# A change to a kernel

A Trainium2 kernel in raw Bass. Each change is traced through the code before it is run; then its result is given, and at the end why.

## The inputs

The reference program's inputs, by name, type and shape:

~~~text
x: float32 [12500, 128]
src: int32 [412500]
dst: int32 [412500]
edge_attr_64: float32 [412500, 64]
edge_weight: float32 [412500]
L0_gnn_W_msg_w: float32 [128, 192]
L0_gnn_W_msg_b: float32 [128]
L0_gnn_W_msg2_w: float32 [128, 128]
L0_gnn_W_msg2_b: float32 [128]
L0_gnn_W_apply_w: float32 [128, 256]
L0_gnn_W_apply_b: float32 [128]
L1_gnn_W_self: float32 [128, 128]
L1_gnn_b_self: float32 [128]
L1_gnn_W_nb: float32 [128, 128]
L1_gnn_b_nb: float32 [128]
L1_gnn_gamma: float32 [128]
L1_gnn_beta: float32 [128]
~~~

## The kernel

This version passes the check below. Parts that the changes do not touch are left out, as marked.

~~~python
import concourse.bass as bass
from concourse import mybir
from contextlib import ExitStack
F32 = mybir.dt.float32
BF16 = mybir.dt.bfloat16
I32 = mybir.dt.int32
ALU = mybir.AluOpType
ACT = mybir.ActivationFunctionType
AX = mybir.AxisListType
ds = bass.ds
P = 128
N = 12500
E = 412500
DE = 64
G = 4
T = -(-E // (P * G)) * G
EP = T * P
NG = T // G
NBODY = NG // 8
NPOOL = -(-NG // 8)
NPAIR = -(-NPOOL // 2)
NTF, NREST = divmod(N, P)
NBATCH = -(-(N + P) // (P * G))
NT = NBATCH * G
NP = NT * P
LEN = EP // P
PARTS = 8
FINAL = [min(T, (E - N + (c + 1) * G * P - 1) // P + 1) for c in range(NBATCH)]
X1_AT = -(-FINAL[0] // G) + 3
X0_AT = X1_AT + 2
LAST_BODIES = X1_AT // 8
BIG = 3.4028234e38
LN_EPS = 1e-5
NORM_EPS = 1e-9
FILLS = -(-T // 512)
NEAR, NEAR_AT_FIRST = 3, 8
WS = ["wn", "wa1", "w2", "wa2", "wself", "wnb"]
BS = ["b_msg", "b2", "b_apply", "b_self", "b_nb", "gamma", "beta"]
def gnn(nc, x, edge_t, src_ring, dst_halo, dst_tiles, tile_base, weight_flat, mats, we, rows, out):
    p_table = nc.dram_tensor("p_table", (NP, P), F32, kind="Internal").ap()
    h_table = nc.dram_tensor("h_table", (NP, P), F32, kind="Internal").ap()
    ht_rows = nc.dram_tensor("ht_rows", (NBATCH * P, G * P), F32, kind="Internal").ap()
    self_rows = nc.dram_tensor("self_rows", (NP, P), F32, kind="Internal").ap()
    coef_flat = [nc.dram_tensor(n, (EP,), F32, kind="Internal").ap() for n in ("inv_flat", "alpha_flat")]
    with ExitStack() as ctx:
        def sb(name, shape, dt=F32):
            return ctx.enter_context(nc.sbuf_tensor(name, shape, dt))
        def sem(name):
            return ctx.enter_context(nc.semaphore(name))
        acc = sb("acc", [P, NP])
        xq = sb("xq", [P, NT, P])
        work = sb("work", [P, (10 * G + T // P + 1) * P])
        dloc = sb("dloc", [P, T])
        coef = sb("coef", [P, T])
# ... lines 55 to 61 left out
        ident = sb("ident", [P, P])
# ... lines 63 to 66 left out
        zeroc = sb("zeroc", [P, 1])
# ... lines 68 to 79 left out
        def bias_rows(n):
            return bias3[:, bias_at[n]:bias_at[n] + 1, :].to_broadcast([P, G, P])
        def over4(n):
            return brow[:, BS.index(n):BS.index(n) + 1, :].to_broadcast([P, G, P])
        def four(ap):
            return ap.rearrange("p (t f) -> p t f", f=P)
        def flat(ap):
            return ap.rearrange("p t f -> p (t f)")
        def tiles(ap):
            return [ap[:, t * P:(t + 1) * P] for t in range(G)]
        def batch(c):
            return ds(c * (G * P), G * P)
        def q_rows(c):
            return xq[:, ds(c * G, G), :]
        def q_tile(c, t):
            return flat(xq[:, ds(c * G + t, 1), :])
        def u_tile(c, t):
            return acc[:, ds(c * (G * P) + t * P, P)]
        def of_tile(arr, c, t):
            return arr[:, ds(c * G + t, 1)]
        def scan_arrays(room):
            halo = room[:, 0:LEN + 2].bitcast(I32)
            eq = room[:, 3 * LEN + 2:3 * LEN + 2 + (LEN + 2) // 2].bitcast(BF16)[:, 0:LEN + 1]
            return halo, room[:, 0:LEN], room[:, LEN + 2:2 * LEN + 2], room[:, 2 * LEN + 2:3 * LEN + 2], eq
        cnt_arrays = scan_arrays(acc)
        soft_arrays = scan_arrays(flat(xq[:, :, :]))
        place = [work[:, 512 * n:512 * n + 512] for n in range(10)]
        stage = four(work[:, 10 * 512:])
        wgt = work[:, 10 * 512:10 * 512 + LEN]
        m1t_sb, m2_sb = place[6:8], place[8:10]
        ef_ring = [work[DE * n:DE * n + DE, 0:2048] for n in range(2)]
        ring4 = [rows_ring[:, 4 * n:4 * n + 4, :] for n in range(6)]
        normed0, ht0, p_out = ring4[0:2], [flat(r) for r in ring4[2:4]], [flat(r) for r in ring4[4:6]]
        rest, split = flat(rows_ring[:, 24:28, :]), flat(rows_ring[:, 28:30, :]).bitcast(BF16)
# ... lines 114 to 117 left out
        banks = [ctx.enter_context(nc.psum_tensor(f"bank{i}", [P, G * P], F32)) for i in range(8)]
        ps_z, ps_m1t, ps_m2, ps_agg = banks[0:2], banks[2:4], banks[4:6], banks[6:8]
# ... lines 120 to 122 left out
        wide = [onehot[:, :, :].rearrange("p n f -> p (n f)")[:, 0:768], *(work[:, 6144 + 768 * n:6912 + 768 * n] for n in range(3))]
        hot_slots.append([[slot[:, 384 * (j // 2) + 128 * (j % 2):384 * (j // 2) + 128 + 256 * (j % 2)] for j in range(G)] for slot in wide])
        names = """weights_loaded counts_in_loaded soft_in_loaded tile_arrays_loaded pad_zeroed constants_made
            vector_order pool_order pool_turns vector_turns
            rows_loaded bias_ready var0_ready root0_ready scale0_ready fourth0_ready limits0_made inverse_order normed0_ready normed0_turned ht0_ready p_in_psum p_ready
            ends_ready ends_turned ends_read carry_ready carry_turned carry_read
            less_max_ready exp_ready scalars_ready scalars_stored
            scalars_staged scalars_turned coef_filled sums_zeroed0 dloc_ready x_reloaded
            counts_made m1t_in_psum m1t_ready m2_in_psum m2_ready onehot0_ready sums0_in_psum sums0_added
            ht_loaded pre_in_psum pre_added x1_in_psum x1_added var1_ready root1_ready scale1_ready h2_ready sums_zeroed1
            h2_turned h2t_ready self_in_psum self_ready
            onehot1_ready sums1_in_psum sums1_added
            squares_ready norms_in_psum norm_root_ready nb_in_psum u_ready
            scalar_order unit_arg_ready unit_root_ready var2_ready root2_ready scale2_ready rows2_ready scaled_ready fin_ready""".split()
        S = {n: sem(n) for n in names}
# ... lines 138 to 144 left out
        def later(c, lag=1):
            return not isinstance(c, int) or c >= lag
        def each(eng, count, body):
            body(0)
            with eng.Fori(1, count) as c:
                body(c)
        def rounds(eng, body, slots, lag=0):
            for c in range(slots):
                body(c, c, 0)
            with eng.Fori(1, NBATCH // slots) as i:
                for h in range(slots):
                    body(slots * i + h, h, i)
            for c in range(NBATCH // slots * slots, NBATCH + lag):
                body(c, c % slots, c // slots)
        def pairs(eng, body, lag=0):
            rounds(eng, body, 2, lag)
        def used(slots, h):
            return (NBATCH - 1 - h) // slots + 1
        def has(c, lag=0):
            return not isinstance(c, int) or 0 <= c - lag < NBATCH
        def before(c, h, i):
            return c - 1, 1 - h, (i if h else i - 1)
# ... lines 167 to 181 left out
        def closing(i, k, step, at):
            if i >= LAST_BODIES:
                step(8 * i + k - at)
        def live(i, k, lag):
            return not isinstance(i, int) or 0 <= 8 * i + k - lag < NG
        class Order:
            def __init__(self, eng, s):
                self.eng, self.s, self.start, self.n = eng, s, 0, 0
            def mark(self, ins):
                self.n += 1
                ins.then_inc(self.s, 1)
                return self.start + self.n
            def after(self, value):
                self.eng.wait_ge(self.s, value)
            def link(self, ins):
                self.n += 1
                ins.then_inc(self.s, 1)
                self.eng.wait_ge(self.s, self.start + self.n)
            def rounds(self, body, slots):
                start = self.start + self.n
                def counted(c, h, i):
                    self.start, self.n = start + c, 0
                    body(c, h, i)
                    assert self.n == 1
                rounds(self.eng, counted, slots)
                self.start, self.n = start + NBATCH, 0
        CHUNKS1 = [*(range(c, c + 2) for c in range(0, 20, 2)), *(range(c, c + 1) for c in range(20, NBATCH))]
        def columns(arr, chunk):
            return arr[:, chunk[0] * G:(chunk[-1] + 1) * G]
        SOFT, STORE, CLEAR, PRE = 18, 46, 48, 51
        LIMITS, MAX_ON, MAX_BACK, LESS_MAX, EXPS, SUM_ON, SUM_BACK, INVERT = 0, 8, 33, 66, 76, 82, 107, 140
        ENDS, ROW, KEEP, SECOND = PARTS, PARTS + 4, PARTS + 8, PARTS + 9
        CARRIES = [(MAX_ON, 0), (MAX_BACK + PARTS, 1), (SUM_ON, 0), (SUM_BACK + PARTS, 1)]
        def soft_at(i, k):
            return 8 * (i - SOFT) + k
        PARTS0 = [range(c, min(c + 3, NBATCH)) for c in range(0, NBATCH, 3)]
        @block.sync
        def _(sp):
            def tiled(table, t0, t1):
                return table[t0 * P:t1 * P, :].rearrange("(t p) f -> p t f", p=P)
            def table_rows(table, c):
                return table[ds(c * (G * P), G * P), :].rearrange("(t p) f -> p t f", p=P)
            def load_x(n):
                t0, t1 = PARTS0[n][0] * G, min((PARTS0[n][-1] + 1) * G, NTF)
                sp.dma_start(xq[:, t0:t1, :], tiled(x, t0, t1)).then_inc(s_x[n], 16)
# ... lines 227 to 236 left out
            def store_p(c, h, i):
                if has(c):
                    sp.wait_ge(S["ht0_ready"], c + 1)
                    sp.dma_start(ht_rows[ds(c * P, P), :], ht0[h]).then_inc(S2["ht_stored"][h], 16)
                if has(c, 1):
                    c, h, i = before(c, h, i)
                    sp.wait_ge(S["p_ready"], c + 1)
                    sp.dma_start(table_rows(p_table, c), four(p_out[h])).then_inc(S2["p_stored"][h], 16)
            for c in range(NBATCH + 1):
                store_p(c, c % 2, c // 2)
                if c % 3 == 2 and c // 3 < 8:
                    some = slice(c // 3 * 16, c // 3 * 16 + 16)
                    sp.dma_start(cnt_arrays[0][some, :], dst_halo[some, :]).then_inc(S["counts_in_loaded"], 16)
            sp.dma_start(dloc[:, :].bitcast(I32), dst_tiles).then_inc(S["tile_arrays_loaded"], 16)
            sp.dma_start(base[:, :], tile_base.partition_broadcast(P)).then_inc(S["tile_arrays_loaded"], 16)
            def store_scalars(n):
                sp.wait_ge(S["scalars_ready"], 2 * PARTS) if n else sp.wait_ge(S["counts_made"], 1)
                tot = (cnt_arrays, soft_arrays)[n][3]
                sp.dma_start(coef_flat[n].rearrange("(p l) -> p l", p=P), tot).then_inc(S["scalars_stored"], 16)
            def stage_scalars(n):
                whole = T // P
                sp.wait_ge(S["scalars_stored"], 16 * n + 16)
                sp.dma_start(stage[:, 0:whole, :], coef_flat[n][0:whole * P * P].rearrange("(b t e) -> t b e", t=P, e=P)).then_inc(S["scalars_staged"], 16)
                sp.dma_start(stage[0:T - whole * P, whole, :], coef_flat[n][whole * P * P:EP].rearrange("(t e) -> t e", e=P)).then_inc(S["scalars_staged"], 16)
            def load_idx(layer, pair):
                h = (pair + layer) % 2
                sp.dma_start(idx[:, h, :], src_ring[pair, :, :]).then_inc(s_idx[layer][h], 16)
            def loads0(i):
                edges0(i, i - PRE if isinstance(i, int) and 0 <= i - PRE < NBATCH else None)
            def load_pre(c):
                if later(c):
                    sp.wait_ge(S["pre_added"], c)
                sp.dma_start(ht_in, ht_rows[ds(c * P, P), :]).then_inc(S["ht_loaded"], 16)
                if not isinstance(c, int) or c < NBATCH - 1:
                    sp.dma_start(xq[:, ds(c * G, G), :], table_rows(x, c)).then_inc(S["x_reloaded"], 16)
                else:
                    sp.dma_start(xq[:, NTF - 1, :], x[(NTF - 1) * P:NTF * P, :]).then_inc(S["x_reloaded"], 16)
                    sp.dma_start(xq[0:NREST, NTF, :], x[NTF * P:N, :]).then_inc(S["x_reloaded"], 16)
            def edges0(i, beside=None):
                for chunk in range(2 * i, min(2 * i + 2, -(-NG // 4))):
                    if chunk >= 2:
                        sp.wait_ge(S["m1t_in_psum"], 4 * chunk - 4)
                    sp.dma_start(ef_ring[chunk % 2], edge_t[chunk, :, :]).then_inc(S2["edges_loaded"][chunk % 2], 16)
                if i >= 2 and i % 2 == 0 and i // 2 + 1 < NPAIR:
                    sp.wait_ge(S["m1t_in_psum"], 8 * i)
                    load_idx(0, i // 2 + 1)
                if beside is not None:
                    load_pre(beside)
            def load_soft():
                sp.wait_ge(S["coef_filled"], FILLS)
                sp.dma_start(soft_arrays[0], dst_halo).then_inc(S["soft_in_loaded"], 16)
                sp.dma_start(wgt, weight_flat.rearrange("(p l) -> p l", p=P)).then_inc(S["soft_in_loaded"], 16)
            for pair in range(2):
                load_idx(0, pair)
            store_scalars(0)
            stage_scalars(0)
            loads0(0)
            at = 1
            def reuse_x():
                sp.wait_ge(S["pad_zeroed"], 2)
                stage_scalars(1)
                loads0(PRE)
            for stop, what in ((2, load_soft), (STORE, lambda: store_scalars(1)), (PRE, reuse_x)):
                for i in range(at, stop):
                    loads0(i)
                at = stop
                what()
            for i in range(PRE + 1, NBODY + 1):
                loads0(i)
# ... lines 306 to 311 left out
            def next_idx(i):
                if i >= 2 and i % 2 == 0 and i // 2 + 1 < NPAIR:
                    sp.wait_ge(S["sums1_in_psum"], 8 * i)
                    load_idx(1, i // 2 + 1)
            def beside1(c, h, i):
                if has(c):
                    if later(c, 2):
                        sp.wait_ge(S["h2_turned"], c - 1)
                    sp.dma_start(four(h2_in[h]), table_rows(h_table, c)).then_inc(S2["h2_loaded"][h], 16)
                if has(c, 2):
                    sp.wait_ge(S["self_ready"], c - 1)
                    sp.dma_start(table_rows(self_rows, c - 2), four(self_out[h])).then_inc(S2["self_stored"][h], 16)
                next_idx(c)
            for c in range(NBATCH + 2):
# ... lines 326 to 329 left out
            def load_self(c):
                if c >= 4:
                    sp.wait_ge(S["u_ready"], c - 3)
                sp.dma_start(four(self_in[c % 4]), table_rows(self_rows, c)).then_inc(S2["self_loaded"][c % 4], 16)
            def store_out(c):
                sp.wait_ge(S["fin_ready"], c + 1)
                done = S2["out_stored"][c % 4]
                if (c + 1) * G > NTF:
                    for t in range(c * G, NTF):
                        sp.dma_start(out[t * P:(t + 1) * P, :], four(fin[c % 4])[:, t - c * G, :]).then_inc(done, 16)
                    sp.dma_start(out[NTF * P:N, :], four(fin[c % 4])[0:NREST, NTF - c * G, :]).then_inc(done, 16)
                else:
                    sp.dma_start(table_rows(out, c), four(fin[c % 4])).then_inc(done, 16)
            for c in range(4):
                load_self(c)
# ... lines 345 to 354 left out
            for h in range(4):
                sp.wait_ge(S2["out_stored"][h], 16 * (used(4, h) + (extra if (NBATCH - 1) % 4 == h else 0)))
        @block.gpsimd
        def _(pool):
            pool.memset(xq[:, NTF:NT, :], 0.0).then_inc(S["pad_zeroed"], 1)
            pool.memset(ident[:, :], 0.0).then_inc(S["pool_order"], 1)
            pool.iota(iota[:, :], [[1, 2 * P]], base=0, channel_multiplier=0,
                      allow_small_or_imprecise_dtypes=True).then_inc(S["constants_made"], 1)
# ... lines 363 to 394 left out
            with pool.Fori(0, NBATCH) as c:
                pool.wait_ge(S["x1_in_psum"], c + 1)
                pool.sem_inc(S["pool_turns"], 1)
                pool.tensor_copy(acc[:, batch(c)], zeroc[:, :].to_broadcast([P, G * P])).then_inc(S["sums_zeroed1"], 1)
            for h in range(2):
                pool.wait_ge(S2["h2_stored"][h], 16 * used(2, h))
# ... lines 401 to 403 left out
        def _(act):
            act.wait_ge(S["constants_made"], 7)
            def root0(n):
                act.wait_ge(S["var0_ready"], n + 1)
                act.activation(columns(sc_a, PARTS0[n]), columns(var, PARTS0[n]), ACT.Sqrt, bias=eps[:, :], scale=1.0 / P).then_inc(S["root0_ready"], 1)
            def table_p(c):
                h = c % 2
                if c < NBATCH:
                    at = c * G + G - 1
                    act.wait_ge(S["scale0_ready"], c // 3 + 1)
                    if c >= 2:
                        act.wait_ge(S["normed0_turned"], c - 1)
                    act.activation(normed0[h][:, G - 1, :], xq[:, at, :], ACT.Identity, bias=mean[:, at:at + 1], scale=sc_a[:, at:at + 1]).then_inc(S["fourth0_ready"], 1)
                if 0 <= c - 1 < NBATCH:
                    c1, h1 = c - 1, 1 - h
                    act.wait_ge(S["normed0_turned"], c1 + 1)
                    if c1 >= 2:
                        act.wait_ge(S["p_in_psum"], c1 - 1)
                        act.wait_ge(S2["ht_stored"][h1], 16 * (c1 // 2))
                    act.activation(ht0[h1], ps_z[h1][:, :], ACT.Relu).then_inc(S["ht0_ready"], 1)
                if 0 <= c - 2 < NBATCH:
                    c2 = c - 2
                    act.wait_ge(S["p_in_psum"], c2 + 1)
                    if c2 >= 2:
                        act.wait_ge(S2["p_stored"][h], 16 * (c2 // 2))
                    act.activation(p_out[h], ps_m1t[h][:, :], ACT.Copy).then_inc(S["p_ready"], 1)
            root0(0)
            for n, part in enumerate(PARTS0):
                if n + 1 < len(PARTS0):
                    root0(n + 1)
                for c in part:
                    table_p(c)
            table_p(NBATCH)
            table_p(NBATCH + 1)
            def fill(n):
                for q in range(FILLS):
                    act.wait_ge(S["scalars_turned"], n * FILLS + q + 1)
                    width = min(512, T - 512 * q)
                    act.activation(coef[:, 512 * q:512 * q + width], ps_m1t[q % 2][:, 0:width], ACT.Copy).then_inc(S["coef_filled"], 1)
            def clear(a, z):
                act.activation(acc[:, a:z], zeroc[:, :].to_broadcast([P, z - a]), ACT.Copy).then_inc(S["sums_zeroed0"], 1)
            act.wait_ge(S["limits0_made"], 1)
            clear(0, LEN + 2)
            act.wait_ge(S["counts_made"], 1)
            clear(LEN + 2, 2 * LEN + 2)
            clear(3 * LEN + 2, NP)
            act.wait_ge(S["dloc_ready"], 1)
            act.wait_ge(S["scalars_stored"], 16)
            clear(2 * LEN + 2, 3 * LEN + 2)
            fill(0)
            def layer0(i):
                for k in range(8):
                    if live(i, k, 0):
                        g, slot = 8 * i + k, k % 2
                        act.wait_ge(S["m1t_in_psum"], g + 1)
                        if later(g, 2):
                            act.wait_ge(S["m2_in_psum"], g - 1)
                        act.activation(m1t_sb[slot], ps_m1t[slot][:, :], ACT.Relu).then_inc(S["m1t_ready"], 1)
                    if live(i, k, 2):
                        g, slot = 8 * i + k - 2, k % 2
                        act.wait_ge(S["m2_in_psum"], g + 1)
                        if later(g, 2):
                            act.wait_ge(S["sums0_in_psum"], g - 1)
                        act.activation(m2_sb[slot], ps_m2[slot][:, :], ACT.Relu).then_inc(S["m2_ready"], 1)
                    if soft_at(i, k) == EXPS:
                        exponentials()
                    closing(i, k, x1_step, X0_AT)
            def x1_step(s):
# ... lines 472 to 476 left out
                if 0 <= c < NBATCH:
# ... lines 478 to 485 left out
                    act.wait_ge(S["h2_ready"], c + 1)
                    act.dma_start(h_table[c * G * P:(c + 1) * G * P, :].rearrange("(t p) f -> p t f", p=P), four(h2_out[h])).then_inc(S2["h2_stored"][h], 16)
            def exponentials():
                act.wait_ge(S["less_max_ready"], PARTS)
                act.activation(wgt, wgt, ACT.Exp).then_inc(S["exp_ready"], 1)
            bodies(act, layer0)
            for s in range(8 * (NPOOL + 1) - X0_AT, NBATCH + 6):
                x1_step(s)
            fill(1)
            def self_part(c, h, i):
                act.wait_ge(S["h2_turned"], c + 1)
                if later(c, 2):
                    act.wait_ge(S["self_in_psum"], c - 1)
                act.activation(h2t[h], ps_m1t[h][:, :], ACT.Copy).then_inc(S["h2t_ready"], 1)
                act.wait_ge(S["self_in_psum"], c + 1)
                if later(c, 2):
                    act.wait_ge(S2["self_stored"][h], 16 * i)
                act.activation(self_out[h], ps_m2[h][:, :], ACT.Copy).then_inc(S["self_ready"], 1)
            for c in range(NBATCH):
                self_part(c, c % 2, c // 2)
            def four_of(arr, c):
                return arr[:, c * G:(c + 1) * G]
# ... lines 508 to 538 left out
        def _(dve):
            order = Order(dve, S["vector_order"])
            link = order.link
            def row_stats(src, c):
                dve.sem_inc(S["vector_turns"], 1)
                for t in range(G):
                    ins = dve.bn_stats(flat(stat6[:, ds(c * G + t, 1), :]), src(c, t))
                return ins
            def mean_and_var():
                me, se, mo, so = (stat6[:, :, n] for n in (1, 2, 4, 5))
                link(dve.tensor_tensor(mean[:, :], me, mo, ALU.subtract))
                link(dve.tensor_tensor(mean[:, :], mean[:, :], mean[:, :], ALU.mult))
                link(dve.scalar_tensor_tensor(var[:, :], mean[:, :], P / 4.0, se, ALU.mult, ALU.add))
                link(dve.tensor_tensor(var[:, :], var[:, :], so, ALU.add))
                link(dve.tensor_scalar(var[:, :], var[:, :], 1.0 / P, None, ALU.mult))
                link(dve.tensor_tensor(mean[:, :], me, mo, ALU.add))
                link(dve.tensor_scalar(mean[:, :], mean[:, :], 0.5, None, ALU.mult))
            def normalise(dst, src, c, scale):
                for t in range(G):
                    ins = dve.tensor_scalar(dst(t), src(c, t), of_tile(mean, c, t), of_tile(scale, c, t), ALU.subtract, ALU.mult)
                return ins
# ... lines 560 to 562 left out
            def cuts(n):
                return [(i * LEN // n, (i + 1) * LEN // n) for i in range(n)]
            def scan(dst, mask, data, op0, op1, initial, back, n):
                way = slice(None, None, -1) if back else slice(None)
                for a, z in cuts(n)[way]:
                    link(dve.tensor_tensor_scan(dst[:, a:z][:, way], mask[:, a:z][:, way], data[:, a:z][:, way], initial, op0, op1))
                    initial = dst[:, a:a + 1] if back else dst[:, z - 1:z]
# ... lines 570 to 592 left out
            def equalities(arrays, n):
                halo, _, _, _, eq = arrays
                for a, z in cuts(n):
                    z += z == LEN
                    link(dve.tensor_tensor(eq[:, a:z], halo[:, a + 1:z + 1], halo[:, a:z], ALU.is_equal))
            def forward(arrays, mask, data, op0, op1, initial, n):
                carried_scan(arrays[2], mask, data, op0, op1, initial, False, n)
            def back_over(arrays, n):
                _, _, fwd, tot, eq = arrays
                same_after = eq[:, 1:LEN + 1]
                for a, z in cuts(n):
                    link(dve.scalar_tensor_tensor(fwd[:, a:z], same_after[:, a:z], 0.0, fwd[:, a:z], ALU.is_equal, ALU.mult))
                carried_scan(tot, same_after, fwd, ALU.mult, ALU.add, 0.0, True, n)
            def raw_stats(n, chunk):
                me, se, mo, so = (stat6[:, chunk[0] * G:(chunk[-1] + 1) * G, j] for j in (1, 2, 4, 5))
                mu, v = columns(mean, chunk), columns(var, chunk)
                link(dve.tensor_tensor(mu, me, mo, ALU.subtract))
                link(dve.scalar_tensor_tensor(v, mu, P / 4.0, mu, ALU.mult, ALU.mult))
                link(dve.tensor_tensor(v, v, se, ALU.add))
                return mu, v, me, mo, so
            def shift_and_scale(chunk):
                r, mu = columns(sc_a, chunk), columns(mean, chunk)
                link(dve.reciprocal(r, r))
                return dve.scalar_tensor_tensor(mu, mu, -0.5, r, ALU.mult, ALU.mult)
# ... lines 617 to 628 left out
            def stats0(n):
                dve.wait_ge(s_x[n], 16 if n < len(PARTS0) - 1 else 32)
                for c in PARTS0[n]:
                    for at in range(c * G, c * G + G):
                        ins = dve.bn_stats(stat6[:, at, :], xq[:, at, :])
                link(ins)
                mu, v, me, mo, so = raw_stats(n, PARTS0[n])
                link(dve.tensor_tensor(mu, me, mo, ALU.add))
                dve.tensor_tensor(v, v, so, ALU.add).then_inc(S["var0_ready"], 1)
            def norm0(n):
                dve.wait_ge(S["root0_ready"], n + 1)
                link(shift_and_scale(PARTS0[n]))
                dve.sem_inc(S["scale0_ready"], 1)
                for c in PARTS0[n]:
                    if c >= 2:
                        dve.wait_ge(S["normed0_turned"], c - 1)
                    for t in range(G - 1):
                        at = c * G + t
                        ins = dve.tensor_scalar(normed0[c % 2][:, t, :], xq[:, at, :], sc_a[:, at:at + 1], mean[:, at:at + 1], ALU.mult, ALU.add)
                    ins.then_inc(S["normed0_ready"], 1)
# ... lines 649 to 659 left out
            dve.sem_inc(S["limits0_made"], 1)
            forward(cnt_arrays, cnt_eq[:, 0:LEN], onec[:, :].to_broadcast([P, LEN]), ALU.mult, ALU.add, 0.0, 1)
            back_over(cnt_arrays, 1)
            dve.sem_inc(S["counts_made"], 1)
            dve.wait_ge(S["tile_arrays_loaded"], 32)
            dve.tensor_tensor(dloc[:, :], dloc[:, :].bitcast(I32), base[:, :], ALU.subtract).then_inc(S["dloc_ready"], 1)
            _, lim, fwd, tot, eq = soft_arrays
            same_before = eq[:, 0:LEN]
            def scan_part(n, dst, mask, data, op0, op1, initial, back):
                parts = cuts(PARTS)[::-1] if back else cuts(PARTS)
                a, z = parts[n]
                way = slice(None, None, -1) if back else slice(None)
                if n:
                    initial = dst[:, z:z + 1] if back else dst[:, a - 1:a]
                link(dve.tensor_tensor_scan(dst[:, a:z][:, way], mask[:, a:z][:, way], data[:, a:z][:, way], initial, op0, op1))
# ... lines 675 to 699 left out
            def masked_part(at):
                if 0 <= at < PARTS:
                    a, z = cuts(PARTS)[at]
                    link(dve.scalar_tensor_tensor(fwd[:, a:z], eq[:, a + 1:z + 1], 0.0, fwd[:, a:z], ALU.is_equal, ALU.mult))
            def softmax_part(q):
# ... lines 705 to 716 left out
                if LESS_MAX <= q < LESS_MAX + PARTS:
                    a, z = cuts(PARTS)[q - LESS_MAX]
                    dve.tensor_tensor(wgt[:, a:z], wgt[:, a:z], tot[:, a:z], ALU.subtract).then_inc(S["less_max_ready"], 1)
                if q == SUM_ON:
                    dve.wait_ge(S["exp_ready"], 1)
                carried_part(q - SUM_ON, 5, fwd, same_before, wgt, ALU.mult, ALU.add, 0.0, False)
                masked_part(q - SUM_BACK)
                carried_part(q - SUM_BACK - PARTS, 6, tot, eq[:, 1:LEN + 1], fwd, ALU.mult, ALU.add, 0.0, True)
                if INVERT <= q < INVERT + 2 * PARTS:
                    a, z = cuts(2 * PARTS)[q - INVERT]
                    link(dve.reciprocal(tot[:, a:z], tot[:, a:z]))
                    dve.tensor_tensor(tot[:, a:z], tot[:, a:z], wgt[:, a:z], ALU.mult).then_inc(S["scalars_ready"], 1)
            def clear_last_tiles():
                dve.wait_ge(S["scalars_stored"], 32)
                dve.memset(xq[:, NTF:NT, :], 0.0).then_inc(S["pad_zeroed"], 1)
            def bases(group):
                _, at = nc.values_load_multi_w_load_instructions(
                    base[0:1, ds(G * group, G)], engines=[mybir.EngineType.DVE], min_val=0, max_val=N,
                    skip_runtime_bounds_check_because="destinations are nodes or N")
                return at
# ... lines 737 to 757 left out
            def x1_sum(c):
                dve.wait_ge(S["x1_in_psum"], c + 1)
                rows4 = xq[:, c * G:c * G + G, :]
                dve.tensor_tensor(rows4, rows4, four(ps_z[c % 2][:, :]), ALU.add).then_inc(S["x1_added"], 1)
            def x1_scale(n, chunk):
                dve.wait_ge(S["root1_ready"], n + 1)
                shift_and_scale(chunk).then_inc(S["scale1_ready"], 1)
# ... lines 765 to 782 left out
            def layer0(i):
                for k in range(8):
                    sums_and_onehots(0, i, k, 4, 2, S["sums0_in_psum"], S["sums0_added"], S["onehot0_ready"])
                    softmax_part(soft_at(i, k))
                    closing(i, k, x1_step, X0_AT)
            def layer0_and_pre(i):
                c = i - PRE
                layer0(i)
                dve.wait_ge(S["pre_in_psum"], c + 1)
                dve.wait_ge(S["x_reloaded"], 16 * c + (32 if isinstance(c, int) and c == NBATCH - 1 else 16))
                dve.tensor_tensor(q_rows(c), q_rows(c), four(ps_z[0][:, :]), ALU.add).then_inc(S["pre_added"], 1)
            dve.wait_ge(S["coef_filled"], FILLS)
            dve.wait_ge(S["sums_zeroed0"], 4)
            inverse_cuts = [0, *range(128, T, 194)]
            inverse = Order(dve, S["inverse_order"])
            def invert_counts(n):
                a, z = inverse_cuts[n], (*inverse_cuts[1:], T)[n]
                inverse.link(dve.reciprocal(coef[:, a:z], coef[:, a:z]))
            between = {n: lambda n=n: invert_counts(n) for n in range(1, len(inverse_cuts))}
# ... lines 802 to 806 left out
            def four_of(arr, c):
                return arr[:, c * G:(c + 1) * G]
            marks = {}
            def tail_step(s):
                def batch_at(lag):
                    return s - lag if 0 <= s - lag < NBATCH else None
# ... lines 813 to 818 left out
                if fin_c is not None:
                    c = fin_c
                    dve.wait_ge(S["scaled_ready"], c + 1)
                    if c >= 4:
                        dve.wait_ge(S2["out_stored"][c % 4], 16 * (c // 4))
                    dve.tensor_tensor(four(fin[c % 4]), four(acc[:, c * G * P:(c + 1) * G * P]), xq[:, c * G:(c + 1) * G, :], ALU.add).then_inc(S["fin_ready"], 1)
                if inv is not None:
                    order.after(marks["inv"])
# ... lines 827 to 875 left out
            def layer1(i):
                for k in range(8):
                    sums_and_onehots(1, i, k, 4, 0, S["sums1_in_psum"], S["sums1_added"], S["onehot1_ready"])
                    closing(i, k, lambda s: tail_step(s - 4), X1_AT)
            distance = onehot[:, :, :].rearrange("p n f -> p (n f)")
            for a in range(0, T // 2, 806):
                two = slice(2 * a, 2 * a + 1612)
                link(dve.tensor_tensor(distance[:, 0:806], base[:, two][:, 1::2], base[:, two][:, 0::2], ALU.subtract))
                link(dve.tensor_tensor(dloc[:, two][:, 1::2], dloc[:, two][:, 1::2], distance[:, 0:806], ALU.add))
            dve.wait_ge(S["coef_filled"], 2 * FILLS)
            dve.wait_ge(S["sums_zeroed1"], NBATCH)
            dve.sem_inc(S["vector_turns"], 1)
            def beside1(i):
                layer1(i)
                dve.tensor_tensor(q_rows(i), q_rows(i), over4("beta"), ALU.add)
# ... lines 891 to 897 left out
        def _(pe):
            def turn(dst, src):
                for d, s in zip(tiles(dst), src):
                    ins = pe.transpose(d, s, ident[:, :])
                return ins
            def products(dst, pairs_of, bias=None):
                if bias is not None:
                    pe.matmul(four(dst), ones_b[:, :], bias_rows(bias), start=True, stop=False)
                for t in range(G):
                    for n, (left, right) in enumerate(pairs_of):
                        ins = pe.matmul(tiles(dst)[t], left[t], right[t] if isinstance(right, list) else right,
                                        start=bias is None and n == 0,
                                        stop=n == len(pairs_of) - 1 and (bias is None or t == G - 1))
                return ins
            def turn_ends(n, back):
                pe.wait_ge(S["ends_ready"], n)
                if n > 1:
                    pe.wait_ge(S["ends_read"], n - 1)
                pe.matmul(ps_z[0][0:1, 0:P], keep[:, 2:3], ident[:, :], start=True, stop=True)
                pe.matmul(ps_z[0][0:1, P:2 * P], keep[:, back:back + 1], ident[:, :], start=True, stop=True).then_inc(S["ends_turned"], 1)
            def turn_carry(n, back):
                pe.wait_ge(S["carry_ready"], n)
                if n > 1:
                    pe.wait_ge(S["carry_read"], n - 1)
                at = (3 if back else 2) * P
                pe.matmul(ps_z[1][:, 0:1], rowk[0:1, at:at + P], onec[0:1, 0:1], start=True, stop=True).then_inc(S["carry_turned"], 1)
# ... lines 924 to 926 left out
            def table_p(c, h, i):
                if has(c):
                    pe.wait_ge(S["normed0_ready"], c + 1)
                    pe.wait_ge(S["fourth0_ready"], c + 1)
                    if later(c, 2):
                        pe.wait_ge(S["ht0_ready"], c - 1)
                    turn(ps_z[h][:, :], [normed0[h][:, t, :] for t in range(G)]).then_inc(S["normed0_turned"], 1)
                if has(c, 1):
                    c, h, i = before(c, h, i)
                    pe.wait_ge(S["ht0_ready"], c + 1)
                    if later(c, 2):
                        pe.wait_ge(S["p_ready"], c - 1)
                    products(ps_m1t[h][:, :], [(tiles(ht0[h]), w["wn"])], "b_msg").then_inc(S["p_in_psum"], 1)
            pairs(pe, table_p, lag=1)
            def fill(n):
                pe.wait_ge(S["scalars_staged"], 32 * n + 32)
                for q in range(FILLS):
                    if n * FILLS + q > 1:
                        pe.wait_ge(S["coef_filled"], n * FILLS + q - 1)
                    for j in range(4 * q, min(4 * q + 4, T // P + 1)):
                        h = min(P, T - j * P)
                        ins = pe.transpose(ps_m1t[q % 2][:, (j % 4) * P:(j % 4) * P + h], stage[0:h, j, :], ident[0:h, 0:h])
                    ins.then_inc(S["scalars_turned"], 1)
            for n, back in ((1, 0), (2, 1)):
                turn_ends(n, back)
                turn_carry(n, back)
            fill(0)
            pe.wait_ge(S["coef_filled"], FILLS)
            def layer0(i):
                for k in range(8):
                    if live(i, k, 0):
                        g, slot = 8 * i + k, k % 2
                        pe.wait_ge(s_rows[0][k], 64 * i + 64)
                        if later(g, 2):
                            pe.wait_ge(S["m1t_ready"], g - 1)
                        for j in range(G):
                            pe.matmul(tiles(ps_m1t[slot])[j], rows_ring[:, G * k + j, :], ident[:, :], start=j == 0, stop=False, is_transpose=True)
                        chunk, rows_of = k // 4, slice(DE * (k // 4), DE * (k // 4) + DE)
                        pe.wait_ge(S2["edges_loaded"][chunk], 16 * i + 16)
                        pe.matmul(ps_m1t[slot][:, :], we_sb[rows_of, :], ef_ring[chunk][:, k % 4 * 512:k % 4 * 512 + 512], start=False, stop=True).then_inc(S["m1t_in_psum"], 1)
                    if live(i, k, 2):
                        g, slot = 8 * i + k - 2, k % 2
                        pe.wait_ge(S["m1t_ready"], g + 1)
                        if later(g, 2):
                            pe.wait_ge(S["m2_ready"], g - 1)
                        products(ps_m2[slot][:, :], [(tiles(m1t_sb[slot]), w["w2"])], "b2").then_inc(S["m2_in_psum"], 1)
                    if live(i, k, 4):
                        g, slot = 8 * i + k - 4, k % 2
                        pe.wait_ge(S["m2_ready"], g + 1)
                        pe.wait_ge(S["onehot0_ready"], g + 1)
                        if later(g, 2):
                            pe.wait_ge(S["sums0_added"], 4 * g - 4)
                        products(ps_agg[slot][:, :], [(tiles(m2_sb[slot]), hot_slots[0][slot])]).then_inc(S["sums0_in_psum"], 1)
                    for n, (start, back) in enumerate(CARRIES):
                        if soft_at(i, k) == start + ROW - 1:
                            turn_ends(3 + n, back)
                        if soft_at(i, k) == start + KEEP - 1:
                            turn_carry(3 + n, back)
                    closing(i, k, x1_product, X0_AT)
            def x1_product(c):
                if 0 <= c < NBATCH:
                    pe.wait_ge(S["sums0_added"], FINAL[c])
                    if c == 0:
                        pe.wait_ge(S["pre_added"], NBATCH)
                    if c >= 2:
                        pe.wait_ge(S["x1_added"], c - 1)
                    products(ps_z[c % 2][:, :], [(tiles(acc[:, c * G * P:(c + 1) * G * P]), w["wa2"])]).then_inc(S["x1_in_psum"], 1)
            def layer0_and_pre(i):
                c = i - PRE
                layer0(i)
                pe.wait_ge(S["ht_loaded"], 16 * c + 16)
                if later(c):
                    pe.wait_ge(S["pre_added"], c)
                else:
                    pe.wait_ge(S["ends_read"], 6)
                    pe.wait_ge(S["carry_read"], 6)
                products(ps_z[0][:, :], [(tiles(ht_in), w["wa1"])], "b_apply").then_inc(S["pre_in_psum"], 1)
            bodies(pe, layer0, beside=layer0_and_pre)
            fill(1)
            pe.wait_ge(S["coef_filled"], 2 * FILLS)
            def layer1(i):
                for k in range(8):
# ... lines 1009 to 1020 left out
            def neighbours(c):
                if 0 <= c < NBATCH:
                    pe.wait_ge(S["squares_ready"], c + 1)
                    if c >= 1:
                        pe.wait_ge(S["norm_root_ready"], c)
                    for t in range(G):
                        at = c * G + t
                        ins = pe.matmul(ps_norm[:, at:at + 1], squares[c % 2][:, t * P:(t + 1) * P], onec[:, :], start=True, stop=True)
                    ins.then_inc(S["norms_in_psum"], 1)
                    if c >= 3:
                        pe.wait_ge(S["u_ready"], c - 2)
                    products(ps_nb[c % 3][:, :], [(tiles(acc[:, c * G * P:(c + 1) * G * P]), w["wnb"])]).then_inc(S["nb_in_psum"], 1)
            def beside1(c, h, i):
                pe.wait_ge(S2["h2_loaded"][h], 16 * i + 16)
                if later(c, 2):
                    pe.wait_ge(S["h2t_ready"], c - 1)
                turn(ps_m1t[h][:, :], tiles(h2_in[h])).then_inc(S["h2_turned"], 1)
                layer1(c)
                pe.wait_ge(S["h2t_ready"], c + 1)
                if later(c, 2):
                    pe.wait_ge(S["self_ready"], c - 1)
                products(ps_m2[h][:, :], [(tiles(h2t[h]), w["wself"])], "b_sn").then_inc(S["self_in_psum"], 1)
# ... lines 1043 to 1046 left out
_ARGS = ["x", "edge_t", "src_ring", "dst_halo", "dst_tiles", "tile_base", "weight_flat", "mats", "we", "rows"]
def kernel(x, src, dst, edge_attr_64, edge_weight, L0_gnn_W_msg_w, L0_gnn_W_msg_b, L0_gnn_W_msg2_w, L0_gnn_W_msg2_b,
# ... lines 1049 to 1051 left out
    import concourse.bacc as bacc
    from concourse.bass_utils import run_bass_kernel_spmd as run
    c = np.ascontiguousarray
    pad = EP - E
    dst_pad = np.pad(np.asarray(dst), (0, pad), constant_values=N)
    src_pad = np.pad(np.asarray(src), (0, pad))
    ends = np.pad(dst_pad, 1, constant_values=-1)
    chunks = -(-NG // 4)
    edges = np.pad(np.asarray(edge_attr_64), ((0, chunks * 2048 - E), (0, 0)))
    wm, wa = np.asarray(L0_gnn_W_msg_w), np.asarray(L0_gnn_W_apply_w)
    arrays = {
        "x": c(x),
        "edge_t": c(edges.reshape(chunks, 2048, DE).transpose(0, 2, 1)),
        "src_ring": c(np.pad(src_pad, (0, NPAIR * 64 * P - EP)).reshape(NPAIR, 64, P).transpose(0, 2, 1)),
        "dst_halo": np.stack([ends[p * LEN:p * LEN + LEN + 2] for p in range(P)]),
        "dst_tiles": c(dst_pad.reshape(T, P).T),
        "tile_base": c(dst_pad.reshape(T, P)[:, 0]),
        "weight_flat": np.pad(np.asarray(edge_weight), (0, pad)),
        "mats": np.stack([wm[:, :P].T, wa[:, :P].T, np.asarray(L0_gnn_W_msg2_w).T, wa[:, P:].T,
                          np.asarray(L1_gnn_W_self), np.asarray(L1_gnn_W_nb)]),
        "we": c(wm[:, P:].T),
        "rows": np.concatenate([np.asarray(v) for v in (L0_gnn_W_msg_b, L0_gnn_W_msg2_b, L0_gnn_W_apply_b, L1_gnn_b_self,
                                                        L1_gnn_b_nb, L1_gnn_gamma, L1_gnn_beta)]),
    }
    nc = bacc.Bacc("TRN2", target_bir_lowering=False, num_devices=1)
    ins = [nc.dram_tensor(f"in_{n}", arrays[n].shape, mybir.dt.from_np(arrays[n].dtype), kind="ExternalInput").ap() for n in _ARGS]
    out = nc.dram_tensor("rows_out", (N, P), F32, kind="ExternalOutput").ap()
# ... lines 1079 to 1082 left out
~~~

## The check

Each version is built for the chip and then run in the instruction-level simulator with its race detector on. The run must end, and the outputs must be finite and agree with the reference within bounds. A version can fail by a data race, a semaphore race, a deadlock, NaN or inf, wrong values, a read of memory that it has not written, or a refusal by the build. The simulator fills memory that was never written with NaN and refuses most reads of bytes that still belong to an earlier tile. The race detector takes semaphore waits and drains, with what follows from them, as order. Queue order serves between TensorE's matmuls and transposes, except in the row-tile case below; on another engine it does not order a compute instruction's write after an earlier compute instruction's read, whatever the distance. It also counts as data races, when nothing orders them, two engines on one PSUM bank and 32-partition quadrant, reads included; two matmuls from different row tiles of one tiling mode into one bank and quadrant; and two Pool instructions in which different Q7 cores both read or both write the same 16 partitions, the cores being counted from each operand's start partition. A wait on an engine's compute instruction covers its earlier compute instructions. Most reads of SBUF or PSUM bytes last written under another tensor's name are refused, padding included.

## Change 1, to the kernel above

~~~diff
--- before.py
+++ after.py
@@ -23,7 +23,10 @@
 NBATCH = -(-(N + P) // (P * G))
 NT = NBATCH * G
 NP = NT * P
-LEN = EP // P
+BLOCKS = 26
+LEN = BLOCKS * P
+ASIDE = T // BLOCKS
+assert T == ASIDE * BLOCKS and ASIDE <= P
 PARTS = 8
 FINAL = [min(T, (E - N + (c + 1) * G * P - 1) // P + 1) for c in range(NBATCH)]
 X1_AT = -(-FINAL[0] // G) + 3
@@ -32,7 +35,7 @@
 BIG = 3.4028234e38
 LN_EPS = 1e-5
 NORM_EPS = 1e-9
-FILLS = -(-T // 512)
+FILLS = -(-BLOCKS // 4)
 NEAR, NEAR_AT_FIRST = 3, 8
 WS = ["wn", "wa1", "w2", "wa2", "wself", "wnb"]
 BS = ["b_msg", "b2", "b_apply", "b_self", "b_nb", "gamma", "beta"]
@@ -41,7 +44,6 @@
     h_table = nc.dram_tensor("h_table", (NP, P), F32, kind="Internal").ap()
     ht_rows = nc.dram_tensor("ht_rows", (NBATCH * P, G * P), F32, kind="Internal").ap()
     self_rows = nc.dram_tensor("self_rows", (NP, P), F32, kind="Internal").ap()
-    coef_flat = [nc.dram_tensor(n, (EP,), F32, kind="Internal").ap() for n in ("inv_flat", "alpha_flat")]
     with ExitStack() as ctx:
         def sb(name, shape, dt=F32):
             return ctx.enter_context(nc.sbuf_tensor(name, shape, dt))
@@ -104,7 +106,6 @@
         cnt_arrays = scan_arrays(acc)
         soft_arrays = scan_arrays(flat(xq[:, :, :]))
         place = [work[:, 512 * n:512 * n + 512] for n in range(10)]
-        stage = four(work[:, 10 * 512:])
         wgt = work[:, 10 * 512:10 * 512 + LEN]
         m1t_sb, m2_sb = place[6:8], place[8:10]
         ef_ring = [work[DE * n:DE * n + DE, 0:2048] for n in range(2)]
@@ -126,8 +127,8 @@
             vector_order pool_order pool_turns vector_turns
             rows_loaded bias_ready var0_ready root0_ready scale0_ready fourth0_ready limits0_made inverse_order normed0_ready normed0_turned ht0_ready p_in_psum p_ready
             ends_ready ends_turned ends_read carry_ready carry_turned carry_read
-            less_max_ready exp_ready scalars_ready scalars_stored
-            scalars_staged scalars_turned coef_filled sums_zeroed0 dloc_ready x_reloaded
+            less_max_ready exp_ready scalars_ready
+            scalars_turned coef_filled sums_zeroed0 dloc_ready x_reloaded
             counts_made m1t_in_psum m1t_ready m2_in_psum m2_ready onehot0_ready sums0_in_psum sums0_added
             ht_loaded pre_in_psum pre_added x1_in_psum x1_added var1_ready root1_ready scale1_ready h2_ready sums_zeroed1
             h2_turned h2t_ready self_in_psum self_ready
@@ -208,7 +209,7 @@
         CHUNKS1 = [*(range(c, c + 2) for c in range(0, 20, 2)), *(range(c, c + 1) for c in range(20, NBATCH))]
         def columns(arr, chunk):
             return arr[:, chunk[0] * G:(chunk[-1] + 1) * G]
-        SOFT, STORE, CLEAR, PRE = 18, 46, 48, 51
+        SOFT, CLEAR, PRE = 18, 48, 51
         LIMITS, MAX_ON, MAX_BACK, LESS_MAX, EXPS, SUM_ON, SUM_BACK, INVERT = 0, 8, 33, 66, 76, 82, 107, 140
         ENDS, ROW, KEEP, SECOND = PARTS, PARTS + 4, PARTS + 8, PARTS + 9
         CARRIES = [(MAX_ON, 0), (MAX_BACK + PARTS, 1), (SUM_ON, 0), (SUM_BACK + PARTS, 1)]
@@ -249,15 +250,6 @@
                     sp.dma_start(cnt_arrays[0][some, :], dst_halo[some, :]).then_inc(S["counts_in_loaded"], 16)
             sp.dma_start(dloc[:, :].bitcast(I32), dst_tiles).then_inc(S["tile_arrays_loaded"], 16)
             sp.dma_start(base[:, :], tile_base.partition_broadcast(P)).then_inc(S["tile_arrays_loaded"], 16)
-            def store_scalars(n):
-                sp.wait_ge(S["scalars_ready"], 2 * PARTS) if n else sp.wait_ge(S["counts_made"], 1)
-                tot = (cnt_arrays, soft_arrays)[n][3]
-                sp.dma_start(coef_flat[n].rearrange("(p l) -> p l", p=P), tot).then_inc(S["scalars_stored"], 16)
-            def stage_scalars(n):
-                whole = T // P
-                sp.wait_ge(S["scalars_stored"], 16 * n + 16)
-                sp.dma_start(stage[:, 0:whole, :], coef_flat[n][0:whole * P * P].rearrange("(b t e) -> t b e", t=P, e=P)).then_inc(S["scalars_staged"], 16)
-                sp.dma_start(stage[0:T - whole * P, whole, :], coef_flat[n][whole * P * P:EP].rearrange("(t e) -> t e", e=P)).then_inc(S["scalars_staged"], 16)
             def load_idx(layer, pair):
                 h = (pair + layer) % 2
                 sp.dma_start(idx[:, h, :], src_ring[pair, :, :]).then_inc(s_idx[layer][h], 16)
@@ -288,15 +280,12 @@
                 sp.dma_start(wgt, weight_flat.rearrange("(p l) -> p l", p=P)).then_inc(S["soft_in_loaded"], 16)
             for pair in range(2):
                 load_idx(0, pair)
-            store_scalars(0)
-            stage_scalars(0)
             loads0(0)
             at = 1
             def reuse_x():
                 sp.wait_ge(S["pad_zeroed"], 2)
-                stage_scalars(1)
                 loads0(PRE)
-            for stop, what in ((2, load_soft), (STORE, lambda: store_scalars(1)), (PRE, reuse_x)):
+            for stop, what in ((2, load_soft), (PRE, reuse_x)):
                 for i in range(at, stop):
                     loads0(i)
                 at = stop
@@ -436,20 +425,14 @@
             table_p(NBATCH)
             table_p(NBATCH + 1)
             def fill(n):
+                by_block = coef[:, :].rearrange("e (p b) -> e b p", b=BLOCKS)
                 for q in range(FILLS):
                     act.wait_ge(S["scalars_turned"], n * FILLS + q + 1)
-                    width = min(512, T - 512 * q)
-                    act.activation(coef[:, 512 * q:512 * q + width], ps_m1t[q % 2][:, 0:width], ACT.Copy).then_inc(S["coef_filled"], 1)
-            def clear(a, z):
-                act.activation(acc[:, a:z], zeroc[:, :].to_broadcast([P, z - a]), ACT.Copy).then_inc(S["sums_zeroed0"], 1)
+                    some = min(4, BLOCKS - 4 * q)
+                    turned = four(ps_m1t[q % 2][:, 0:some * P])
+                    act.activation(by_block[:, 4 * q:4 * q + some, :], turned[:, :, 0:ASIDE], ACT.Copy).then_inc(S["coef_filled"], 1)
             act.wait_ge(S["limits0_made"], 1)
-            clear(0, LEN + 2)
-            act.wait_ge(S["counts_made"], 1)
-            clear(LEN + 2, 2 * LEN + 2)
-            clear(3 * LEN + 2, NP)
-            act.wait_ge(S["dloc_ready"], 1)
-            act.wait_ge(S["scalars_stored"], 16)
-            clear(2 * LEN + 2, 3 * LEN + 2)
+            act.activation(acc[:, 0:LEN + 2], zeroc[:, :].to_broadcast([P, LEN + 2]), ACT.Copy).then_inc(S["sums_zeroed0"], 1)
             fill(0)
             def layer0(i):
                 for k in range(8):
@@ -663,6 +646,10 @@
             dve.sem_inc(S["counts_made"], 1)
             dve.wait_ge(S["tile_arrays_loaded"], 32)
             dve.tensor_tensor(dloc[:, :], dloc[:, :].bitcast(I32), base[:, :], ALU.subtract).then_inc(S["dloc_ready"], 1)
+            link(dve.memset(acc[:, LEN + 2:2 * LEN + 2], 0.0))
+            link(dve.memset(acc[:, 3 * LEN + 2:NP], 0.0))
+            dve.wait_ge(S["scalars_turned"], FILLS)
+            link(dve.memset(acc[:, 2 * LEN + 2:3 * LEN + 2], 0.0))
             _, lim, fwd, tot, eq = soft_arrays
             same_before = eq[:, 0:LEN]
             def scan_part(n, dst, mask, data, op0, op1, initial, back):
@@ -725,9 +712,9 @@
                 if INVERT <= q < INVERT + 2 * PARTS:
                     a, z = cuts(2 * PARTS)[q - INVERT]
                     link(dve.reciprocal(tot[:, a:z], tot[:, a:z]))
-                    dve.tensor_tensor(tot[:, a:z], tot[:, a:z], wgt[:, a:z], ALU.mult).then_inc(S["scalars_ready"], 1)
+                    dve.tensor_tensor(wgt[:, a:z], tot[:, a:z], wgt[:, a:z], ALU.mult).then_inc(S["scalars_ready"], 1)
             def clear_last_tiles():
-                dve.wait_ge(S["scalars_stored"], 32)
+                dve.wait_ge(S["scalars_ready"], 2 * PARTS)
                 dve.memset(xq[:, NTF:NT, :], 0.0).then_inc(S["pad_zeroed"], 1)
             def bases(group):
                 _, at = nc.values_load_multi_w_load_instructions(
@@ -792,7 +779,8 @@
                 dve.wait_ge(S["x_reloaded"], 16 * c + (32 if isinstance(c, int) and c == NBATCH - 1 else 16))
                 dve.tensor_tensor(q_rows(c), q_rows(c), four(ps_z[0][:, :]), ALU.add).then_inc(S["pre_added"], 1)
             dve.wait_ge(S["coef_filled"], FILLS)
-            dve.wait_ge(S["sums_zeroed0"], 4)
+            dve.wait_ge(S["sums_zeroed0"], 1)
+            dve.wait_ge(S["dloc_ready"], 1)
             inverse_cuts = [0, *range(128, T, 194)]
             inverse = Order(dve, S["inverse_order"])
             def invert_counts(n):
@@ -939,13 +927,15 @@
                     products(ps_m1t[h][:, :], [(tiles(ht0[h]), w["wn"])], "b_msg").then_inc(S["p_in_psum"], 1)
             pairs(pe, table_p, lag=1)
             def fill(n):
-                pe.wait_ge(S["scalars_staged"], 32 * n + 32)
+                pe.wait_ge(S["scalars_ready"], 2 * PARTS) if n else pe.wait_ge(S["counts_made"], 1)
+                if n == 0:
+                    pe.wait_ge(S["p_ready"], NBATCH)
+                values = (cnt_arrays[3], wgt)[n]
                 for q in range(FILLS):
                     if n * FILLS + q > 1:
                         pe.wait_ge(S["coef_filled"], n * FILLS + q - 1)
-                    for j in range(4 * q, min(4 * q + 4, T // P + 1)):
-                        h = min(P, T - j * P)
-                        ins = pe.transpose(ps_m1t[q % 2][:, (j % 4) * P:(j % 4) * P + h], stage[0:h, j, :], ident[0:h, 0:h])
+                    for j in range(4 * q, min(4 * q + 4, BLOCKS)):
+                        ins = pe.transpose(ps_m1t[q % 2][:, j % 4 * P:j % 4 * P + P], values[:, j * P:(j + 1) * P], ident[:, :])
                     ins.then_inc(S["scalars_turned"], 1)
             for n, back in ((1, 0), (2, 1)):
                 turn_ends(n, back)
@@ -1055,7 +1045,8 @@
     pad = EP - E
     dst_pad = np.pad(np.asarray(dst), (0, pad), constant_values=N)
     src_pad = np.pad(np.asarray(src), (0, pad))
-    ends = np.pad(dst_pad, 1, constant_values=-1)
+    scanned = P * LEN
+    ends = np.pad(np.pad(dst_pad, (0, scanned - EP), constant_values=N), 1, constant_values=-1)
     chunks = -(-NG // 4)
     edges = np.pad(np.asarray(edge_attr_64), ((0, chunks * 2048 - E), (0, 0)))
     wm, wa = np.asarray(L0_gnn_W_msg_w), np.asarray(L0_gnn_W_apply_w)
@@ -1066,7 +1057,7 @@
         "dst_halo": np.stack([ends[p * LEN:p * LEN + LEN + 2] for p in range(P)]),
         "dst_tiles": c(dst_pad.reshape(T, P).T),
         "tile_base": c(dst_pad.reshape(T, P)[:, 0]),
-        "weight_flat": np.pad(np.asarray(edge_weight), (0, pad)),
+        "weight_flat": np.pad(np.asarray(edge_weight), (0, scanned - E)),
         "mats": np.stack([wm[:, :P].T, wa[:, :P].T, np.asarray(L0_gnn_W_msg2_w).T, wa[:, P:].T,
                           np.asarray(L1_gnn_W_self), np.asarray(L1_gnn_W_nb)]),
         "we": c(wm[:, P:].T),
~~~

### Trace

1. The diff, hunk by hunk.
 - Constants: `LEN = BLOCKS * P` = 26·128 = 3328 (was 3224). `ASIDE` = 3224/26 = 124. `FILLS` = 7 (was 7).
 - `coef_flat`, `stage`, `STORE`, and the semaphores `scalars_stored` and `scalars_staged` go.
 - SP loses the stores and the stagings, with their waits on `counts_made`, `scalars_ready` and `scalars_stored`.
 - ACT `fill` writes `coef` through `by_block` out of `ps_m1t`. Only one of the four `acc` clears stays on ACT.
 - DVE gains three linked memsets of `acc`, writes alpha into `wgt` instead of `tot`, and has new waits in `clear_last_tiles` and before layer 0.
 - PE `fill` transposes `cnt_arrays[3]` or `wgt` directly, into `ps_m1t` (banks 2, 3).
 - Host: `ends` and `weight_flat` are padded to 128·3328 = 425984.

2. Constants. T = ceil(412500/512)·4 = 3224 and 124·26 = 3224, so the assert holds. EP = 412672. NBATCH = 25, NT = 100, NP = 12800.

3. Do the scan arrays still fit? halo is 0:3330, fwd 3330:6658, tot 6658:9986, eq 9986:11651 with (3330)//2 = 1665 words = 3330 bf16, of which 3329 are taken. The room is 12800 columns. The zeroed tail of `xq` starts at 97·128 = 12416, above 11651. `equalities` ends at z = 3329 and reads `halo[:, 1:3330]`, inside. `work` has (40+25+1)·128 = 8448 columns and `wgt` is 5120:8448, which ends exactly there. No allocation grows in the printed lines.

4. Host shapes. `ends` has 425986 entries; row 127 takes 127·3328 = 422656 up to 425986, complete. `weight_flat` has E + (425984 − E) = 425984, which `"(p l) -> p l"` splits to 3328, the width of `wgt`. `dst_tiles` and `tile_base` still use `dst_pad` of EP.

5. Index mapping. Transposing block j gives out[e, p] = values[p, 128j+e], flat edge 3328p + 128j + e, which is tile 26p + j, edge e. `by_block` is `"e (p b) -> e b p"`, b = 26, so column 26p + b. Both agree. q = 0 writes blocks 0..3; q = 3 blocks 12..15; q = 6 has `some` = 2, blocks 24, 25. Partitions p < 124 cover every one of the 3224 columns. Source and destination are both [128, some, 124], ACT reads fp32 PSUM and writes SBUF, which is legal. Each bank takes at most 512 fp32.

6. Do the added N edges spoil values? Partitions 124..127 hold only N, so that segment has 172 + 13312 = 13484 edges. It lies after every real edge; backward carries from 124 enter only the N part of partition 123. Counts of N stay above zero, so the reciprocal is finite; weights there are 0. A partition wholly of one segment is a new case for `carried_scan` and `carried_part`, which are left out. Their row of end values beside a row of keep flags (`turn_ends`) has the form of a carry through several partitions. Only row N = 12500 would feel it, and output stops before that row.

7. PE `fill(0)`: reads tot. The producer is DVE; `counts_made` follows `back_over`. The printed parts of that path are linked, the tail of `carried_scan` is left out. The banks: `table_p` on ACT reads `ps_m1t` up to batch 24. Formerly SP's waits carried that order. Now `pe.wait_ge(S["p_ready"], NBATCH)` does. For q = 2, PE waits `coef_filled` ≥ 1, so ACT has read bank 2; q = 6 waits ≥ 5. While PE writes bank 3, ACT may read bank 2, a different bank. Four transposes share a bank, but each overwrites its own columns and nothing accumulates.

8. The clears. ACT zeroes 0:3330 after `limits0_made`, as before. DVE zeroes fwd 3330:6658 and eq 9986:12800 after the printed scans that read them, which are linked. The tot region 6658:9986 is zeroed after `dve.wait_ge(S["scalars_turned"], FILLS)`, i.e. 7: the seventh increment sits on PE's last transpose, and TensorE matmuls complete in program order, so all reads are over. The four ranges tile 0..12800 without a gap. Could a DVE sum meet an unfinished memset? Each is linked, and ACT's part is waited for by `sums_zeroed0` ≥ 1.

9. Does this cycle? ACT's clear needs only `limits0_made`; then fill 0 needs PE turns; PE needs `counts_made` and `p_ready` 25, both issued earlier on DVE and ACT. DVE waits for 7 turns, PE for `coef_filled` up to 5, ACT for turns only. DVE is not needed in between. `dloc_ready` is incremented earlier on DVE itself. No cycle.

10. Removed SP waits. `loads0(0)` now may write `ef_ring`, `work[:, 0:2048]`, before `counts_made`. Is anything of the count phase there? The printed arrays of that phase lie in `acc`; `normed0`, `ht0`, `p_out`, `rest` and `split` lie in `rows_ring`; SP has already waited for `p_ready` 25. Lines 114 to 117 and 570 to 592 are left out, so a scratch in `work` cannot be excluded there. `load_soft` keeps its wait on `coef_filled` 7, which through PE implies `counts_made`, hence the end of DVE's `norm0` reads of `xq`; ACT's own reads precede its fill.

11. Alpha. `dve.tensor_tensor(wgt[:, a:z], tot[:, a:z], wgt[:, a:z], ...)` rewrites its own input at the same indices. Earlier reads of `wgt` by the sum scan are linked in `scan_part`; ACT's Exp is covered by `exp_ready`. The reciprocal before it is linked. The 16 cuts are 208 wide and cover 3328. INVERT runs at q = 140..155, bodies 35 to 37, before CLEAR = 48, so the own-engine wait for 16 in `clear_last_tiles` can be met. SP's `pad_zeroed` 2 then covers the last unlinked reads of tot before `load_pre` overwrites `xq`.

12. PE `fill(1)` reads `wgt` after `scalars_ready` 16. Must these bytes survive until the end of layer 0? The old `stage` occupied exactly 5120:8448 from body 51 to the same fill, so no other user has that span then. The wide one-hot slots (6144:8448) are written by DVE after `coef_filled` 14, which follows the turns. For the banks, layer 0's last m1t reads are covered by `m1t_ready` waits before the m2 products. `coef` is overwritten after PE waited for all `onehot0_ready`, which DVE posts after reading it.

13. Could left-out lines name `STORE`, `stage` or the dropped semaphores? `bodies` is left out; no printed line does.

14. Weighing: no fault was followed to a failure. The riskiest new access is DVE's zeroing of tot while PE transposes it, closed by `dve.wait_ge(S["scalars_turned"], FILLS)`; next is PE's write to `ps_m1t`, closed by the `p_ready` wait. What remains is the early `ef_ring` load against unseen scratch. The version is expected to pass.

Verdict before the run: it passes the check (chance of passing: 86 in 100).

### Result

The version passed the check. It also gave the right result on a Trainium2 chip.

## Why change 1 passed

A near version failed with a data race:

~~~text
PsumBankConflict: PSUM bank conflict (core 0): PE WRITE(bank2) and the earlier Activation READ(bank2) both use PSUM bank 2, partitions 0-31, and nothing orders them: the earlier instruction is Activation instruction #84 and engine PE is only synchronized with Activation instructions through #82.
Prior Instruction I-22409 : ACT Activation wait:S[p_stored_0]>=192 out=[dt.float32@rows_ring_set+2048:[[4096, 128], [1, 512]]] in=[dt.float32@bank2_set:[[512, 128], [1, 512]], 0, 1, 0] func=ActivationFunctionType.Copy  update:S[p_ready]++1
[cut]
~~~

From that version to this one:

~~~diff
--- before.py
+++ after.py
@@ -929,4 +929,6 @@
             def fill(n):
                 pe.wait_ge(S["scalars_ready"], 2 * PARTS) if n else pe.wait_ge(S["counts_made"], 1)
+                if n == 0:
+                    pe.wait_ge(S["p_ready"], NBATCH)
                 values = (cnt_arrays[3], wgt)[n]
                 for q in range(FILLS):
~~~

The easiest place to break is PE's first transpose into `ps_m1t`, bank 2. SP waits for `p_ready` 25 inside `store_p`, which stays; the removed code stored and staged the counts after that wait, and PE followed through `scalars_staged`. Now PE reads `cnt_arrays[3]` directly. Its `counts_made` wait orders it after DVE's scan, not after ACT's last copies.

The near version lacks only `pe.wait_ge(S["p_ready"], NBATCH)`. Its message names ACT's Copy from bank 2 with wait `p_stored_0` >= 192. In `table_p(26)`, `c2` = 24 and 16·12 = 192, so this is the final batch's copy. PE was synchronized only through #82, likely the batch 24 Relu that `ht0_ready` 25 covers; the copy itself is #84. The PE write is not named in the printed part, but is likely a `fill(0)` transpose with q = 0. With `p_ready` at 25, both last copies, from banks 3 and 2, are complete.

The deciding rule comes from the message and the PSUM skill page: two engines on one bank and quadrant need an order, reads included.

The other new overlap, DVE zeroing tot, is held back by `dve.wait_ge(S["scalars_turned"], FILLS)`, whose seventh increment is on PE's last transpose.

The trace in hindsight. The forecast was right. Step 7 decided it: it names the `ps_m1t` hazard, the lost SP order and the new `p_ready` wait. Step 14 ranks it second, behind the tot clear, which step 8 closes correctly. Steps 6, 7, 10 and 13 say that they meet left-out code (`carried_scan`, `carried_part`, lines 114 to 117 and 570 to 592, `bodies`). Step 12 also rests on unseen code without saying so: that DVE posts `onehot0_ready` after it reads `coef`, and that no other user holds the `wgt` span. The pass settles, for the checker, the doubts about scratch in `work`, a partition wholly of one segment, and dropped names. The correct chip result agrees on values.

To carry over. When a DRAM round trip issued by a third engine is replaced by a direct read, list every wait that engine made, not only the one for the data. Check that the consumer still waits for the last reader of each PSUM bank that it then writes.
